# A change to a kernel

A Trainium2 kernel in raw Bass. Each change is traced through the code before it is run; then its result is given, and at the end why.

## The inputs

From the reference program:

~~~python
kernel_name = 'mk_conv_preact_d4_conv_nchw2048_r4_1588b6'
~~~

The reference program's inputs, by name, type and shape:

~~~text
x: float32 [4, 512, 16, 32]
L0_conv_gate_w: float32 [8, 512]
L0_conv_w1: float32 [8, 1024, 512]
L0_conv_w2: float32 [8, 512, 1024]
L0_conv_w3: float32 [8, 1024, 512]
L1_conv_w3: float32 [512, 1, 3]
L1_conv_w7: float32 [512, 1, 7]
L1_conv_w15: float32 [512, 1, 15]
L1_conv_w_mix: float32 [32, 96]
L2_conv_w3: float32 [512, 1, 3]
L2_conv_w7: float32 [512, 1, 7]
L2_conv_w15: float32 [512, 1, 15]
L2_conv_w_mix: float32 [32, 96]
L3_conv_w3: float32 [512, 1, 3]
L3_conv_w7: float32 [512, 1, 7]
L3_conv_w15: float32 [512, 1, 15]
L3_conv_w_mix: float32 [32, 96]
~~~

## The kernel

This version passes the check below. Parts that the changes do not touch are left out, as marked.

~~~python
# ... lines 1 to 6 stand in the diff
TILES = BATCH * QUARTERS
TOKENS = BATCH * SEQ
TOP_K = 2
KD = D // P
KF = F // P
GROUP = SEQ // 32
GROUP_LANES = GROUP // QUARTERS
EPS = 1e-5
MAX_BLOCKS = (TOP_K * TOKENS + E * (P - 1)) // P
COLUMNS = MAX_BLOCKS + 3
VALUES = 3
LANES = 4
PARTS_OF_WEIGHT = 2
LOW = -3.0e38
FREE = 1
LAYERS, HEADS, HD = 3, 16, 32
SCALES = (3, 7, 15)
GROUPS = D // HD
COLS = SEQ
SPAN = GROUP_LANES
SPANS = COLS // SPAN
GROUP_SIZE = GROUP * D
PAIR = 2
LEAD = 4
# ... lines 31 to 33 left out
CHUNKS = 2 * (E - 1)
FILTERS_FREE = 128
# ... lines 36 to 40 left out
def head_runs(h):
# ... lines 42 to 46 left out
            runs.append([s, j, 1, taken])
        taken += windows(s)
# ... lines 49 to 60 stand in the diff
def same_batches(pair, other):
# ... lines 62 to 72 stand in the diff
    _at = RING_AT[-1] + head_windows(HEAD_SEQUENCE[_i - 1][1]) if _i else 0
    if _at + head_windows(_h) > RING:
        _at = 0
    _old = [_n for _n in range(_i)
            if RING_AT[_n] < _at + head_windows(_h) and _at < RING_AT[_n] + head_windows(HEAD_SEQUENCE[_n][1])]
    RING_AT.append(_at)
    RING_AFTER.append(max((_n + 1 for _n, (_layer, _head, _) in enumerate(TASKS)
                           if _old and (_layer, _head) == HEAD_SEQUENCE[_old[-1]]), default=None))
# ... lines 81 to 119 stand in the diff
        def sb(name, shape, dt=f32):
            return ctx.enter_context(nc.sbuf_tensor(name, shape, dt))
# ... lines 122 to 149 stand in the diff
        filter_sb = late_rows[:, 0:4 * LAGS].rearrange("p (i s n) -> p i s n", i=2, s=2)
        taps_sb = late_rows[:, 4 * LAGS:4 * LAGS + CHUNKS * sum(SCALES)].rearrange("p (c k) -> p c k", c=CHUNKS)
        mix_at = 4 * LAGS + CHUNKS * sum(SCALES)
# ... lines 153 to 175 left out
        thresholds = sb("thresholds", [P, TILES])
# ... lines 177 to 179 left out
        restart, totals, running = (
# ... lines 181 to 184 left out
        nblocks = sb("nblocks", [P, 4, E])
        slot_id = sb("slot_id", [P, TOP_K, TILES], i32)
        slot_low = sb("slot_low", [P, TOP_K, TILES])
# ... lines 188 to 194 stand in the diff
        hT_ps = ps("hT_ps", [P, KF, P])
        y_ps = ps("y_ps", [P, 512])
# ... lines 197 to 200 left out
        x_in = [sem(f"x_in{b}") for b in range(BATCH)]
        gate_in = sem("gate_in")
        acc_ready = sem("acc_ready")
        consts = sem("consts")
# ... lines 205 to 207 left out
        stat_ps = sem("stat_ps")
# ... lines 209 to 230 left out
        put_ok = sem("put_ok")
        row_ok = sem("row_ok")
# ... lines 233 to 264 stand in the diff
            eng.dma_start(w13_raw[:, k], w13T[bass.ds(e, 1), k].rearrange("o p t n -> (o p) t n"))\
               .then_inc(w13_in[k], 16)
        def load_w2(eng, e, half):
# ... lines 268 to 288 stand in the diff
                sp.dma_start(rows[:, b * QUARTERS:(b + 1) * QUARTERS, 0:D], x_rows[b]).then_inc(x_in[b], 16)
            for k in range(KD):
                load_w13(sp, 0, k)
            sp.wait_ge(weight_block_ok, PARTS_OF_WEIGHT * TOP_K)
            for half in range(2):
                load_w2(sp, 0, half)
            sp.dma_start(taps_sb, taps).then_inc(taps_in, 16)
            sp.dma_start(mix_sb, mixT).then_inc(taps_in, 16)
            with sp.Fori(1, E) as e:
                for k in range(KD):
                    sp.wait_ge(w13_ok, (e - 1) * KD + k + 1)
                    if k >= 2:
                        sp.wait_ge(w13_in[k - 2], 16 * (e + 1))
                    load_w13(sp, e, k)
                for half in range(2):
                    sp.wait_ge(w2_ok, (e - 1) * 2 + half + 1)
                    sp.wait_ge(w13_in[KD - 2 + half], 16 * (e + 1))
                    load_w2(sp, e, half)
                for i in range(2):
                    wait_apart(sp, filter_ok, e * 2 + (i - 1), sp_passed)
                    for q in range(QUARTERS):
                        sp.dma_start(by_group(q)[:, bass.ds(e * 8 + (4 * i - 8), P // HD)],
                                     filter_sb[:, i].rearrange("p s n -> p (s n)")).then_inc(filters_out, 16)
        @block.gpsimd
        def _(pool):
            steps = [0]
            def step(ins):
                steps[0] += 1
                ins.then_inc(pool_step, 1)
                pool.wait_ge(pool_step, steps[0])
# ... lines 319 to 324 stand in the diff
                                         pattern=[[-GROUP_LANES, P // GROUP_LANES], [0, GROUP_LANES]],
                                         channel_multiplier=1))
# ... lines 327 to 330 left out
            nc.gpsimd.memset(ones, 1.0).then_inc(consts, 1)
# ... lines 332 to 350 left out
            nc.gpsimd.memset(restart[:, :, 0:1], 0.0).then_inc(consts, 1)
            pool.wait_ge(w13_in[KD - 1], 16)
# ... lines 353 to 358 stand in the diff
                wait_apart(pool, fetch_ok, g + 1, passed)
                pool.indirect_dma_start(
                    out=block_row[:, :], out_offset=None, in_=x_by_row,
                    in_offset=bass.IndirectOffsetOnAxis(fetch[:, 0:1].bitcast(u32), 0)).then_inc(row_in, 16)
            def add_block(g):
                wait_apart(pool, added, 16 * (g + 1), y_free)
                nc.gpsimd.tensor_copy(put[:, :], to_row[:, bass.ds(g + 1, 1)]).then_inc(put_ok, 1)
                wait_apart(pool, put_ok, g + 1, passed)
                wait_apart(pool, y_ok, g + 1 + FREE, passed)
                pool.indirect_dma_start(
                    out=acc[:, :], out_offset=bass.IndirectOffsetOnAxis(put[:, 0:1].bitcast(u32), 0),
                    in_=y_row[:, :], in_offset=None, compute_op=ALU.add).then_inc(added, 16)
# ... lines 371 to 377 left out
            def body(e, g, first):
                if isinstance(g, int):
                    return
                pool.wait_ge(xT_done, g + 1)
                fetch_rows(g + 1)
# ... lines 383 to 390 stand in the diff
        @block.scalar
        def _(act):
            act.sem_inc(y_ok, FREE)
            act.dma_start(gate_sb[:, :, :], gate_wT).then_inc(gate_in, 16)
# ... lines 395 to 397 left out
            def copy_gate_xT(b):
                if b >= 2:
                    act.wait_ge(gate_done, b - 1)
                for k in range(KD):
                    act.wait_ge(gxT_ps, KD * b + k + 1)
# ... lines 403 to 447 left out
            def body(e, g, first):
# ... lines 449 to 452 left out
                act.wait_ge(up_done, KD * (g + 1))
# ... lines 454 to 458 left out
                    act.wait_ge(values_ok, 1)
            act.wait_ge(table_ready, 1)
# ... lines 461 to 467 stand in the diff
        @block.vector
        def _(dve):
            steps = [0]
            def step(ins):
                steps[0] += 1
                ins.then_inc(d_step, 1)
                dve.wait_ge(d_step, steps[0])
            def flush():
                dve.wait_ge(d_step, steps[0])
            def count(ins):
                steps[0] += 1
                ins.then_inc(d_step, 1)
# ... lines 480 to 490 left out
            def variance(b):
                dve.wait_ge(stat_ps, 2 * b + 2)
                nc.vector.tensor_scalar(rstd[:, b, 0:1], up_ps[:, 1, b:b + 1], gmv[:, b, 1:2], EPS, ALU.add, ALU.add).then_inc(rooted, 1)
            def normalise(b):
# ... lines 495 to 497 left out
                nc.vector.tensor_scalar(r, r, gmv[:, b, 0:1], rstd[:, b, 2:3], ALU.subtract, ALU.mult).then_inc(normed, 1)
            dve.sem_inc(filters_out, FILTERS_FREE)
# ... lines 500 to 502 left out
                variance(b)
                normalise(b)
# ... lines 505 to 511 stand in the diff
                step(nc.vector.tensor_tensor(eq[:, t, :], source[:, t], best[:, top, t, None].to_broadcast(bc), ALU.is_equal))
                step(nc.vector.tensor_tensor(score[:, t, :], eq[:, t, :], rev[:, None, :].to_broadcast(bc), ALU.mult))
                step(nc.vector.tensor_reduce(best[:, which, t], score[:, t, :], axis=AX.X, op=ALU.max))
                step(nc.vector.tensor_tensor(onehot[:, t], score[:, t, :], best[:, which, t, None].to_broadcast(bc), ALU.is_equal))
            for first_batch, end_batch in ((0, BATCH - 1), (BATCH - 1, BATCH)):
# ... lines 517 to 522 left out
                nc.vector.tensor_tensor(mask[:, t, :], pick1[:, t, :], pick2[:, t, :], ALU.add).then_inc(mask_ready, 1)
# ... lines 524 to 536 left out
            step(nc.vector.tensor_tensor(over[:, :, :], running[:, :, TILES - 1:TILES].to_broadcast([P, E, TILES]),
                                         thresholds[:, None, :].to_broadcast([P, E, TILES]), ALU.is_gt))
            step(nc.vector.tensor_reduce(nblocks[:, 0, :], over[:, :, :], axis=AX.X, op=ALU.add))
# ... lines 540 to 545 stand in the diff
                                         hT_ps[:, 0, :].rearrange("p (i e) -> p i e", e=E), ALU.subtract))
            step(nc.vector.tensor_tensor(both_slots, slot[:, None, :, :].to_broadcast([P, TOP_K, TILES, E]), both_picks, ALU.mult))
            step(nc.vector.tensor_reduce(best[:, 6:8, :], both_slots, axis=AX.X, op=ALU.add))
# ... lines 549 to 553 left out
            for j in range(TOP_K):
                count(nc.vector.tensor_tensor(at_block[:, j], block_row_at[:, None, :].to_broadcast(wide),
                                              slot_base[:, j, :, None].to_broadcast(wide), ALU.is_equal))
                nc.vector.tensor_tensor(place[:, j], slot_row[:, None, :].to_broadcast([P, TILES, P]),
                                        slot_low[:, j, :, None].to_broadcast([P, TILES, P]), ALU.is_equal).then_inc(place_ok, 1)
# ... lines 559 to 568 left out
            def expand_weights():
                for j in range(TOP_K):
                    for v in range(PARTS_OF_WEIGHT):
                        nc.vector.tensor_tensor(weight_block[:, j, :, v, :], at_block[:, j],
                                                weight_part[:, v, j, :, None].bitcast(f32).to_broadcast(wide),
                                                ALU.mult).then_inc(weight_block_ok, 1)
# ... lines 575 to 578 left out
                dve.sem_inc(route_ok, 1)
            def take_targets():
# ... lines 581 to 586 stand in the diff
                step(nc.vector.tensor_copy(row_value[:, 0:2, 1:1 + COLUMNS], lanes[:, 0]))
                step(nc.vector.tensor_tensor(row_value[:, 0:2, 1:1 + COLUMNS], row_value[:, 0:2, 1:1 + COLUMNS], lanes[:, 1], ALU.add))
            def take_weights():
                dve.wait_ge(values_done, 1)
                step(nc.vector.tensor_copy(row_value[:, 2, 1:1 + COLUMNS], y_ps[:, 0:COLUMNS]))
                nc.vector.tensor_tensor(row_value[:, 2, 1:1 + COLUMNS], row_value[:, 2, 1:1 + COLUMNS],
                                        y_ps[:, COLUMNS:2 * COLUMNS], ALU.add).then_inc(values_ok, 1)
            def normalise_rows(g):
                at = slice(g + 1, g + 2) if isinstance(g, int) else bass.ds(g + 1, 1)
                dve.wait_ge(row_in, 16 * (g + 1))
                nc.vector.tensor_scalar(block_row[:, :], block_row[:, :], row_value[:, 0, at], row_value[:, 1, at],
                                        ALU.subtract, ALU.mult).then_inc(row_ok, 1)
# ... lines 599 to 609 left out
            def after_first(e, g0):
# ... lines 611 to 616 left out
                for i in range(2):
                    c = bass.ds(e * 2 + (i - 2), 1)
                    tap = 0
                    for s, k in enumerate(SCALES):
                        at = SCALE_AT[s] + (QUARTERS - 1) * HD
                        last = nc.vector.tensor_tensor(
# ... lines 623 to 636 left out
            def hT_low(g):
                dve.wait_ge(hT_hi_ok, g + 1)
                nc.vector.tensor_tensor(hT_lo[:, :, :], hT_ps[:, :, :], hT_hi[:, :, :].bitcast(f32),
                                        ALU.subtract).then_inc(hT_ok, 1)
# ... lines 641 to 664 left out
            split_w13(0, 0, [1])
            xT_low(0)
# ... lines 667 to 674 stand in the diff
            pe.wait_ge(pool_step, 5)
            def group_means(b):
                pe.wait_ge(averaged, b + 1)
                nc.tensor.matmul(up_ps[:, 0, 2 * b:2 * b + 2], group_mean[:, :], mv[:, b, :], start=True, stop=True).then_inc(stat_ps, 1)
            def group_deviation(b):
                pe.wait_ge(centred, b + 1)
                nc.tensor.matmul(up_ps[:, 1, b:b + 1], group_mean[:, :], dev[:, b, 1:2], start=True, stop=True).then_inc(stat_ps, 1)
            def transpose_batch(b):
                pe.wait_ge(normed, b + 1)
                for k in range(KD):
                    if b:
                        pe.wait_ge(gxT_sb, KD * (b - 1) + k + 1)
                    for q in range(QUARTERS):
                        last = nc.tensor.transpose(gate_banks[k][:, q * P:(q + 1) * P],
                                                   rows[:, b * QUARTERS + q, k * P:(k + 1) * P], ident[:, :])
                    last.then_inc(gxT_ps, 1)
            def gate_product(b, chunks):
                if b and 0 in chunks:
                    pe.wait_ge(logits_T_ok, b)
                for k in chunks:
                    pe.wait_ge(gxT_sb, KD * b + k + 1)
                    last = nc.tensor.matmul(xT_ps[0:E, :], gate_sb[:, k, :], gate_xT[:, b % 2, k, :],
# ... lines 697 to 699 left out
            def transpose_logits(b):
                pe.wait_ge(logits_T_ok, b + 1)
                for q in range(QUARTERS):
                    i = b * QUARTERS + q
                    last = nc.tensor.transpose(logits_bank(b)[:, i * E:(i + 1) * E], logits_T[:, q * P:(q + 1) * P], ident[0:E, 0:E])
# ... lines 705 to 708 left out
            for b in range(BATCH):
# ... lines 710 to 716 left out
                if b + 1 < BATCH:
                    group_deviation(b + 1)
# ... lines 719 to 725 stand in the diff
            def find_rows(j):
                pe.wait_ge(place_ok, j + 1)
                pe.wait_ge(id_block_ok, j + 1)
                for i in range(TILES):
                    last = nc.tensor.matmul(hT_ps[:, 1, 0:COLUMNS], place[:, j, i, :], id_block[:, j, i, :],
                                            start=(j == 0 and i == 0), stop=(j == TOP_K - 1 and i == TILES - 1))
                return last
            def find_lanes(j):
                pe.wait_ge(lane_block_ok, LANES * (j + 1))
                for i in range(TILES):
                    last = nc.tensor.matmul(hT_ps[:, 5:7, :].rearrange("p k n -> p (k n)")[:, 0:LANES * COLUMNS], place[:, j, i, :],
# ... lines 737 to 739 left out
            def find_weights(j):
                pe.wait_ge(weight_block_ok, PARTS_OF_WEIGHT * (j + 1))
                for i in range(TILES):
                    last = nc.tensor.matmul(y_ps[:, 0:PARTS_OF_WEIGHT * COLUMNS], place[:, j, i, :],
# ... lines 744 to 746 left out
            def next_rows(g):
                pe.wait_ge(row_ok, g + 1)
                for k in range(KD):
                    last = nc.tensor.transpose(xT_ps[:, k * P:(k + 1) * P], block_row[:, k * P:(k + 1) * P], ident[:, :])
                last.then_inc(xT_done, 1)
            def down(g, w2_count):
                pe.wait_ge(y_ok, g + FREE)
                pe.wait_ge(w2_ok, w2_count)
                pe.wait_ge(hT_hi_ok, g + 1)
                for k in range(KF):
                    for b in (w2_hi, w2_lo):
                        nc.tensor.matmul(y_ps[:, :], hT_hi[:, k, :], b[:, k, :], start=(k == 0 and b is w2_hi), stop=False)
                pe.wait_ge(hT_ok, g + 1)
                for k in range(KF):
                    last = nc.tensor.matmul(y_ps[:, :], hT_lo[:, k, :], w2_hi[:, k, :], start=False, stop=(k == KF - 1))
                last.then_inc(down_done, 1)
            def body(e, g, first):
                pe.wait_ge(xT_ok, g + 1)
                for k in range(KD):
                    pe.wait_ge(w13_ok, KD * e + (k + 1))
                    for a, b in ((xT_hi, w13_hi), (xT_hi, w13_lo), (xT_lo, w13_hi)):
                        for t, o in ((0, gate_ps), (1, up_ps)):
                            for n in range(2):
                                last = nc.tensor.matmul(o[:, n, :], a[:, k, :], b[:, k, t, n * 512:(n + 1) * 512],
# ... lines 771 to 780 left out
                for k in range(KF):
                    last = nc.tensor.transpose(hT_ps[:, k, :], hidden[:, k * P:(k + 1) * P], ident[:, :])
                last.then_inc(hT_done, 1)
            pe.wait_ge(table_ready, 1)
            find_rows(0)
            find_rows(1).then_inc(ids_done, 1)
            find_lanes(0)
# ... lines 788 to 797 stand in the diff
    begin = (QUARTERS - 1) * HD
    filter_rows = phase_rows[:, begin:begin + CHUNKS * P // HD * 2 * LAGS].rearrange("p (j n) -> p j n", n=LAGS)
    with ExitStack() as ctx:
        def sb(name, shape, dt=f32):
            return ctx.enter_context(nc.sbuf_tensor(name, shape, dt))
# ... lines 803 to 812 stand in the diff
        partial = [sb(f"partial{i}", [P, 2, SPANS]) for i in range(2)]
        mean = sb("mean_c", [P, SPANS])
        msq = sb("msq_c", [P, SPANS])
# ... lines 816 to 822 stand in the diff
        lane_dev = sb("lane_dev", [P, PAIR])
        lane_dev2 = sb("lane_dev2", [P, PAIR])
# ... lines 825 to 835 stand in the diff
        lane_root = sem("lane_root")
        spread = sem("spread")
# ... lines 838 to 849 left out
        stat_step = sem("stat_step")
        rooted = sem("rooted_c")
# ... lines 852 to 858 stand in the diff
            return slice(0, SPANS) if pair is None else slice(pair * SPANS // 2, (pair + 1) * SPANS // 2)
        def batches(pair):
# ... lines 861 to 872 left out
        def _(sp):
            def load_rows(b):
                sp.dma_start(rowed[:, b], acc_rows[b]).then_inc(rows_in[b], 16)
            def load_filters(i):
                l, h = HEAD_SEQUENCE[i]
                if RING_AFTER[i] is not None:
                    sp.wait_ge(head_done, RING_AFTER[i])
                for s, j0, n, taken in head_runs(h):
# ... lines 881 to 893 stand in the diff
                sp.wait_ge(placed, tasks)
                for b in bs:
# ... lines 896 to 905 stand in the diff
                act.wait_ge(lane_step, LANE_STEPS * pair + LANE_VARIANCE)
                nc.scalar.activation(lane_std[:, :], lane_var[:, :], ACT.Sqrt).then_inc(lane_root, 1)
            def take_stream(i):
                j, pair = PIECES[i]
                act.wait_ge(turned, i + 1)
                nc.scalar.activation(stream[:, j, columns(pair)], turn_ps[i % 2][:, columns(pair)], ACT.Copy).then_inc(streamed, 1)
# ... lines 912 to 927 left out
            def place(n):
# ... lines 929 to 931 left out
                for b in batches(pair):
                    last = nc.scalar.activation(rowed[:, b, :, h * HD:(h + 1) * HD],
# ... lines 934 to 967 left out
        def _(dve):
            def lane_steps(pair):
                at = LANE_STEPS * pair
                for b in range(PAIR):
                    dve.wait_ge(rows_in[PAIR * pair + b], 16)
                    for q in range(QUARTERS):
                        nc.vector.bn_stats(bn[:, b, q, :], rowed[:, PAIR * pair + b, q, :]).then_inc(lane_step, 1)
                dve.wait_ge(lane_step, at + PAIR * QUARTERS)
                for b in range(PAIR):
                    nc.vector.bn_aggr(lane[:, b, :], bn[:, b, :, :].rearrange("p q s -> p (q s)")).then_inc(lane_step, 1)
                group = lane_group[:, PAIR * pair:PAIR * (pair + 1), :]
                dve.wait_ge(lane_stat, 2 * pair + 1)
                nc.vector.tensor_copy(group.rearrange("p b s -> p (b s)"), stat_ps[:, 0, 0, 0:2 * PAIR]).then_inc(lane_step, 1)
                dve.wait_ge(lane_step, at + PAIR * QUARTERS + PAIR + 1)
# ... lines 982 to 987 stand in the diff
                                            rowed[:, PAIR * pair + b].rearrange("p q (j d) -> p j q d", d=HD),
                                            group[:, b, 0:1], None, ALU.subtract).then_inc(first_ok, 1)
                dve.wait_ge(lane_stat, 2 * pair + 2)
                nc.vector.scalar_tensor_tensor(lane_var[:, :], stat_ps[:, 1, 0, 0:PAIR], EPS, group[:, :, 1], ALU.add, ALU.add).then_inc(lane_step, 1)
                dve.wait_ge(lane_root, pair + 1)
                nc.vector.reciprocal(lane_rstd[:, PAIR * pair:PAIR * (pair + 1)], lane_std[:, :]).then_inc(lane_step, 1)
            def take_spread(pair):
                dve.wait_ge(spread, pair + 1)
                nc.vector.tensor_copy(rstd[:, spans(pair)], stat_ps[:, 0, 1, spans(pair)]).then_inc(stat_step, 1)
# ... lines 997 to 1023 left out
            def add(n):
# ... lines 1025 to 1030 left out
            def reduce(r, last_task, heads, pair):
# ... lines 1032 to 1035 left out
                nc.vector.tensor_reduce(into[:, 0, spans(pair)],
                                        stream[:, heads.start:heads.stop, columns(pair)].rearrange("p n (g f) -> p g n f", f=SPAN),
                                        axis=AX.XY, op=ALU.add).then_inc(reduced, 1)
                dve.wait_ge(squared, last_task + 1)
                first = SQUARE_AT[heads.start]
                nc.vector.tensor_reduce(into[:, 1, spans(pair)],
                                        squares[:, first:first + len(heads), columns(pair)].rearrange("p n (g f) -> p g n f", f=SPAN),
                                        axis=AX.XY, op=ALU.add).then_inc(reduced, 1)
# ... lines 1044 to 1069 left out
            norm_first(HALVES)
            for i in range(HALVES, len(PIECES)):
# ... lines 1072 to 1079 stand in the diff
                part = PARTS * (l - 1)
                for k in range(EARLY, TAIL):
# ... lines 1082 to 1111 left out
                norm(l, 6)
                for i in range(6, len(PIECES)):
# ... lines 1114 to 1121 stand in the diff
                add(base + k)
        @block.tensor
        def _(pe):
# ... lines 1125 to 1137 left out
            def turn(i):
# ... lines 1139 to 1142 left out
                for b in batches(pair):
                    last = nc.tensor.transpose(turn_ps[i % 2][:, b * P:(b + 1) * P], stream[:, j, b * P:(b + 1) * P], ident[:, :])
                last.then_inc(turned, 1)
            def unturn(n):
# ... lines 1147 to 1151 left out
                for b in batches(pair):
                    last = nc.tensor.transpose(turn_ps[k % 2][:, b * P:(b + 1) * P], stream[:, h, b * P:(b + 1) * P], ident[:, :])
                last.then_inc(unturned, 1)
            def total(l, part):
# ... lines 1156 to 1162 left out
                nc.tensor.matmul(stat_ps[:, 0, :, spans(pair)], whole[:, :], partial[r % 2][:, :, spans(pair)],
                                 start=(part == 0), stop=(part == PARTS - 1), skip_group_check=True).then_inc(totalled, 1)
# ... lines 1165 to 1170 stand in the diff
                bs = batches(pair)
                place = head_ps[n % BANKS][:, columns(pair)].rearrange("p (b n) -> p b n", n=P)
                at = RING_AT[i]
                units = head_units(h)
                for u, (s, j) in enumerate(units):
# ... lines 1176 to 1178 left out
                    for a in range(windows(s)):
# ... lines 1180 to 1188 left out
                        last = nc.tensor.matmul(place, kernel_hi, x_lo, start=False, stop=(u == len(units) - 1 and a == windows(s) - 1))
                    at += windows(s)
                last.then_inc(head_done, 1)
            def between(n, u):
                l, k = divmod(n, LAYER_TASKS)
                if l == 0 and k == 0:
# ... lines 1195 to 1210 stand in the diff
                if l == LAYERS - 1:
                    if u == 1 and k >= 9:
# ... lines 1213 to 1219 stand in the diff
            for i in range(3):
                turn(i)
# ... lines 1222 to 1228 stand in the diff
                            turn(i)
            for m in (2, 1):
                unturn(LAYERS * LAYER_TASKS - m)
_OUT = (BATCH, SEQ, 16, 32)
def kernel(**inputs):
# ... lines 1234 to 1238 left out
    w13T = np.stack([w.transpose(0, 2, 1).reshape(E, KD, P, F) for w in (w1, w3)], axis=3)
    w2T = w2.transpose(0, 2, 1).reshape(E, KF, P, D).transpose(0, 2, 1, 3)
    gate_wT = a["L0_conv_gate_w"].T.reshape(KD, P, E).transpose(1, 0, 2)
    taps = np.zeros((P, CHUNKS, sum(SCALES)), np.float32)
    mixT = np.zeros((P, CHUNKS, len(SCALES), HD), np.float32)
# ... lines 1244 to 1259 left out
~~~

## The check

Each version is built for the chip and then run in the instruction-level simulator with its race detector on. The run must end, and the outputs must be finite and agree with the reference within bounds. A version can fail by a data race, a semaphore race, a deadlock, NaN or inf, wrong values, a read of memory that it has not written, or a refusal by the build. The simulator fills memory that was never written with NaN and refuses most reads of bytes that still belong to an earlier tile.

## Change 1, to the kernel above

~~~diff
--- before.py
+++ after.py
@@ -1,6 +1,7 @@
 import concourse.bass as bass
 from concourse import mybir
 from contextlib import ExitStack
+from dataclasses import dataclass
 P = 128
 BATCH, SEQ, D, F, E = 4, 512, 512, 1024, 8
 QUARTERS = SEQ // P
@@ -49,12 +50,12 @@
     return runs
 def head_windows(h):
     return sum(windows(s) for s, _ in head_units(h))
-HEAD_ORDER = (11, 12, 13, 14, 15, 10, 6, 7, 8, 9, 0, 1, 2, 3, 4, 5)
-LAYER_ORDER = ([(h, pair) for pair in range(2) for h in (11, 12)] + [(h, None) for h in HEAD_ORDER[2:13]]
+HEAD_ORDER = (11, 12, 6, 13, 14, 15, 10, 7, 8, 9, 0, 1, 2, 3, 4, 5)
+LAYER_ORDER = ([(h, pair) for pair in range(2) for h in HEAD_ORDER[:3]] + [(h, None) for h in HEAD_ORDER[3:13]]
                + [(h, pair) for pair in range(2) for h in (3, 4, 5)])
 LAYER_TASKS = len(LAYER_ORDER)
 TAIL = LAYER_TASKS - 6
-EARLY = 4
+EARLY = 6
 TASKS = [(l, h, pair) for l in range(LAYERS) for h, pair in LAYER_ORDER]
 PIECES = [(j, pair) for pair in range(2) for j in range(1, 7)] + [(j, None) for j in (*range(7, GROUPS), 0)]
 HALVES = 6
@@ -62,11 +63,12 @@
     return pair is None or other is None or pair == other
 PIECE_OF = {(j, pair): max(i for i, (group, part) in enumerate(PIECES) if group == j and same_batches(part, pair))
             for j in range(GROUPS) for pair in (0, 1, None)}
+EARLY_AT = {PIECE_OF[8, None]: range(3), PIECE_OF[12, None]: range(3, EARLY)}
 def last_use(l, i):
     j, pair = PIECES[i]
     return max(n for n, (layer, h, part) in enumerate(TASKS)
                if layer == l and same_batches(part, pair) and any(group == j for _, group in head_units(h)))
-RING = 52
+RING = 48
 HEAD_SEQUENCE = [(l, h) for l in range(LAYERS) for h in HEAD_ORDER]
 RING_AT, RING_AFTER, RING_COUNT = [], [], []
 for _i, (_l, _h) in enumerate(HEAD_SEQUENCE):
@@ -81,39 +83,74 @@
     RING_COUNT.append((_l + 1) * len(head_runs(_h)))
 BANKS = 5
 SCALED = 2
-SQUARES = 5
-SQUARE_AT = {h: n for hs in ((11, 12, 13, 14, 15), (6, 7, 8, 9, 10), (0, 1, 2, 3, 4), (5,)) for n, h in enumerate(hs)}
-REDUCTIONS = ((6, range(11, 16), None), (11, range(6, 11), None), (14, range(0, 3), None),
-              (16, range(3, 5), 0), (17, range(5, 6), 0), (19, range(3, 5), 1), (20, range(5, 6), 1))
+SQUARES = 6
+SQUARE_AT = {**{h: h - 10 for h in range(11, 16)}, **{h: h - 6 for h in range(6, 11)}, **{h: h for h in range(5)}, 5: 0}
+REDUCTIONS = ((8, range(11, 16), None), (12, range(6, 11), None), (15, range(0, 3), None),
+              (17, range(3, 5), 0), (18, range(5, 6), 0), (20, range(3, 5), 1), (21, range(5, 6), 1))
 PARTS = len(REDUCTIONS)
 PART_END = (5, 7)
-SQUARE_AFTER = {h: parts for hs, parts in (((11, 12, 13, 14, 15), 0), ((6, 7, 8, 9, 10), 1), ((0, 1, 2, 3, 4), 2), ((5,), 3))
+SQUARE_AFTER = {h: parts for hs, parts in (((6, 11, 12, 13, 14, 15), 0), ((7, 8, 9, 10), 1), ((0, 1, 2, 3, 4), 2), ((5,), 3))
                 for h in hs}
 LANE_STATS, LANE_CENTRED, LANE_VARIANCE, LANE_STEPS = 10, 13, 14, 15
 STAT_FIRST, STAT_VARIANCE, STAT_STEPS = 2, 4, 5
-TURNS = {(2, 1): (9,), (2, 2): (10, 11), (3, 1): (12, 13), (3, 2): (14, 15), (4, 1): (16,), (4, 2): (17, 18),
-         (5, 1): (19,), (5, 2): (20, 21)}
-STORES = ((7, 11, 16, range(BATCH)), (12, 6, 11, range(BATCH)), (18, 0, 6, range(PAIR)),
-          (18, 0, 3, range(PAIR, BATCH)), (21, 3, 6, range(PAIR, BATCH)))
+TURNS = {(3, 1): (9,), (3, 2): (10, 11), (4, 1): (12, 13), (4, 2): (14, 15), (5, 1): (16,), (5, 2): (17, 18),
+         (6, 1): (19,), (6, 2): (20, 21)}
+STORES = ((9, 11, 16, range(BATCH)), (13, 6, 11, range(BATCH)), (19, 0, 6, range(PAIR)),
+          (19, 0, 3, range(PAIR, BATCH)), (22, 3, 6, range(PAIR, BATCH)))
 def build(nc, x, gate_wT, w13T, w2T, taps, mixT, out):
     f32, f32r, i32, u32 = mybir.dt.float32, mybir.dt.float32r, mybir.dt.int32, mybir.dt.uint32
     ALU, ACT, AX = mybir.AluOpType, mybir.ActivationFunctionType, mybir.AxisListType
     acc = nc.dram_tensor("acc", [TOKENS + P, D], f32).ap()
     filters = nc.dram_tensor("filters", [QUARTERS, HD, ROW_OF_FILTERS], f32).ap()
     with ExitStack() as ctx:
-        def sb(name, shape):
-            return ctx.enter_context(nc.sbuf_tensor(name, shape, f32))
+        def sb(name, shape, dt=f32):
+            return ctx.enter_context(nc.sbuf_tensor(name, shape, dt))
+        def sem(name):
+            return ctx.enter_context(nc.semaphore(name))
         ident = sb("ident", [P, P])
         group_mean = sb("group_mean", [P, P])
-        filters_out = ctx.enter_context(nc.semaphore("filters_out"))
-        experts_part(nc, x, gate_wT, w13T, w2T, acc, ident, group_mean, taps, mixT, filters, filters_out)
-        conv_part(nc, acc, out, filters, filters_out, ident, group_mean)
+        whole = sb("whole", [P, P])
+        y_row = sb("y_row", [P, D])
+        to_row = sb("to_row", [P, 1 + COLUMNS], i32)
+        put = sb("put", [P, 1], i32)
+        row_value = sb("row_value", [P, VALUES, 1 + COLUMNS])
+        table = sb("table", [1, E + 1], i32)
+        lasting = Lasting(ident, group_mean, whole, y_row, to_row, put, row_value, table, sem("filters_out"), sem("up_done"),
+                          sem("down_done"), sem("w13_ok"), sem("w2_ok"), sem("added"), sem("sp_passed"), sem("split_zeroed"), sem("pair_end_ok"))
+        block = ctx.enter_context(nc.Block(name="layers"))
+        experts_part(nc, block, ctx, x, gate_wT, w13T, w2T, acc, taps, mixT, filters, lasting)
+        conv_part(nc, block, ctx, acc, out, filters, lasting)
+@dataclass
+class Lasting:
+    ident: object
+    group_mean: object
+    whole: object
+    y_row: object
+    to_row: object
+    put: object
+    row_value: object
+    table: object
+    filters_out: object
+    up_done: object
+    down_done: object
+    w13_ok: object
+    w2_ok: object
+    added: object
+    sp_passed: object
+    split_zeroed: object
+    pair_end_ok: object
+def last_block_of(eng, table, e):
+    return eng.value_load(table[0:1, bass.ds(e, 1)], min_val=0, max_val=MAX_BLOCKS - 1)
 def wait_apart(eng, semaphore, value, counter):
     eng.wait_ge(semaphore, value)
     eng.sem_inc(counter, 1)
-def experts_part(nc, x, gate_wT, w13T, w2T, acc, ident, group_mean, taps, mixT, filters, filters_out):
+def experts_part(nc, block, lasting_ctx, x, gate_wT, w13T, w2T, acc, taps, mixT, filters, lasting):
     f32, f32r, i32, u32 = mybir.dt.float32, mybir.dt.float32r, mybir.dt.int32, mybir.dt.uint32
     ALU, ACT, AX = mybir.AluOpType, mybir.ActivationFunctionType, mybir.AxisListType
+    ident, group_mean, y_row, to_row, put, row_value, table = (
+        lasting.ident, lasting.group_mean, lasting.y_row, lasting.to_row, lasting.put, lasting.row_value, lasting.table)
+    filters_out, up_done, down_done, w13_ok, w2_ok, added, sp_passed = (
+        lasting.filters_out, lasting.up_done, lasting.down_done, lasting.w13_ok, lasting.w2_ok, lasting.added, lasting.sp_passed)
     x_rows = x.rearrange("b (p q) h w -> b p q (h w)", q=QUARTERS)
     x_by_row = x.rearrange("b t h w -> (b t) (h w)")
     with ExitStack() as ctx:
@@ -122,28 +159,24 @@
         def ps(name, shape):
             return ctx.enter_context(nc.psum_tensor(name, shape, f32))
         def sem(name):
-            return ctx.enter_context(nc.semaphore(name))
+            return lasting_ctx.enter_context(nc.semaphore(name))
+        front = sb("front", [P, 2 * KD * 2 * F + KD * P], f32r)
+        w13_hi, w13_lo = (front[:, n * KD * 2 * F:(n + 1) * KD * 2 * F].rearrange("p (k t n) -> p k t n", k=KD, t=2) for n in range(2))
+        xT_hi = front[:, 2 * KD * 2 * F:].rearrange("p (k n) -> p k n", k=KD)
+        rows = sb("rows", [P, TILES, D])
         w13_raw = sb("w13_raw", [P, KD, 2, F])
-        w13_hi = sb("w13_hi", [P, KD, 2, F], f32r)
-        w13_lo = sb("w13_lo", [P, KD, 2, F], f32r)
         w2_raw = sb("w2_raw", [P, KF, D])
         w2_hi = sb("w2_hi", [P, KF, D], f32r)
         w2_lo = sb("w2_lo", [P, KF, D], f32r)
-        rows = sb("rows", [P, TILES, D])
+        hT_hi = sb("hT_hi", [P, KF, P], f32r)
+        hT_lo = sb("hT_lo", [P, KF, P], f32r)
+        xT_lo = sb("xT_lo", [P, KD, P], f32r)
         block_row = sb("block_row", [P, D])
         logits_T = block_row[0:E, :]
-        xT_hi = sb("xT_hi", [P, KD, P], f32r)
-        xT_lo = sb("xT_lo", [P, KD, P], f32r)
         silu = sb("silu", [P, F])
         hidden = sb("hidden", [P, F])
-        hT_hi = sb("hT_hi", [P, KF, P], f32r)
-        hT_lo = sb("hT_lo", [P, KF, P], f32r)
-        y_row = sb("y_row", [P, D])
         from_row = sb("from_row", [P, COLUMNS], i32)
-        to_row = sb("to_row", [P, 1 + COLUMNS], i32)
-        row_value = sb("row_value", [P, VALUES, 1 + COLUMNS])
         fetch = sb("fetch", [P, 1], i32)
-        put = sb("put", [P, 1], i32)
         gate_sb = sb("gate_sb", [P, KD, E])
         early_w2 = w2_raw[:, :, :].rearrange("p k n -> p (k n)")
         late_rows = rows[:, :, :].rearrange("p i n -> p (i n)")
@@ -188,7 +221,9 @@
         slot_base = sb("slot_base", [P, TOP_K, TILES])
         block_row_at = sb("block_row_at", [P, COLUMNS])
         pick_weight = sb("pick_weight", [P, TOP_K, TILES])
-        table = sb("table", [1, E], i32)
+        pair_end_ok = lasting.pair_end_ok
+        pair_over = sb("pair_over", [1, TILES])
+        pair_end = sb("pair_end", [1, 1])
         xT_ps = ps("xT_ps", [P, 512])
         gate_ps = ps("gate_ps", [P, 2, 512])
         up_ps = ps("up_ps", [P, 2, 512])
@@ -233,32 +268,25 @@
         w13_in = [sem(f"w13_in{k}") for k in range(KD)]
         w2_in = [sem(f"w2_in{k}") for k in range(2)]
         w13_hi_ok = sem("w13_hi_ok")
-        w13_ok = sem("w13_ok")
         w2_hi_ok = sem("w2_hi_ok")
-        w2_ok = sem("w2_ok")
         row_in = sem("row_in")
         xT_done = sem("xT_done")
         xT_hi_ok = sem("xT_hi_ok")
         xT_ok = sem("xT_ok")
-        up_done = sem("up_done")
         silu_ok = sem("silu_ok")
         hidden_ok = sem("hidden_ok")
         hT_done = sem("hT_done")
         hT_hi_ok = sem("hT_hi_ok")
         hT_ok = sem("hT_ok")
-        down_done = sem("down_done")
         y_ok = sem("y_ok")
         values_ok = sem("values_ok")
         y_free = sem("y_free")
-        added = sem("added")
         passed = sem("passed")
-        sp_passed = sem("sp_passed")
         taps_in = sem("taps_in")
         filter_zero = sem("filter_zero")
         product_ok = sem("product_ok")
         filter_hi_ok = sem("filter_hi_ok")
         filter_ok = sem("filter_ok")
-        block = ctx.enter_context(nc.Block(name="experts", no_gpsimd_drain=True))
         def by_group(q):
             return filters[q, :, q * HD:q * HD + CHUNKS * P // HD * 2 * LAGS].rearrange("r (a n) -> r a n", n=2 * LAGS)
         def load_w13(eng, e, k):
@@ -268,21 +296,19 @@
             k = slice(half * KF // 2, (half + 1) * KF // 2)
             eng.dma_start(w2_raw[:, k], w2T[bass.ds(e, 1), :, k].rearrange("o p t n -> (o p) t n"))\
                .then_inc(w2_in[half], 16)
-        def last_block_of(eng, e):
-            return eng.value_load(table[0:1, bass.ds(e, 1)], min_val=0, max_val=MAX_BLOCKS - 1)
         def all_blocks(eng, new_expert, body, after_first):
             def one_expert(e, first):
                 if not isinstance(e, int):
                     new_expert(e, first)
                 body(e, first, True)
                 after_first(e, first)
-                last = last_block_of(eng, e)
+                last = last_block_of(eng, table, e)
                 with eng.If(last > first):
                     with eng.Fori(first + 1, last + 1) as g:
                         body(e, g, False)
             one_expert(0, 0)
             with eng.Fori(1, E) as e:
-                one_expert(e, last_block_of(eng, e - 1) + 1)
+                one_expert(e, last_block_of(eng, table, e - 1) + 1)
         @block.sync
         def _(sp):
             for b in range(BATCH):
@@ -319,6 +345,7 @@
             step(nc.gpsimd.memset(ident[:, :], 0.0))
             step(nc.gpsimd.affine_select(out=ident[:, :], in_=ident[:, :], compare_op=ALU.not_equal, fill=1.0,
                                          base=0, pattern=[[-1, P]], channel_multiplier=1))
+            nc.gpsimd.memset(lasting.whole[:, :], 1.0 / GROUP_SIZE).then_inc(consts, 1)
             step(nc.gpsimd.memset(group_mean[:, :], 1.0 / GROUP_LANES))
             blocks = group_mean[:, :].rearrange("p (a c) -> p a c", c=GROUP_LANES)
             step(nc.gpsimd.affine_select(out=blocks, in_=blocks, compare_op=ALU.is_ge, fill=0.0, base=0,
@@ -353,6 +380,9 @@
             pool.dma_start(acc[0:TOKENS, :].rearrange("(p a) n -> p (a n)", p=P),
                            x.rearrange("b (p a) h w -> (b p) (a h w)", a=TOKENS // P)).then_inc(acc_ready, 16)
             pool.dma_start(acc[TOKENS:TOKENS + P, :], pad_row).then_inc(added, 16)
+            def zero_split(pool):
+                leads = front[:, :].rearrange("p (n c) -> p n c", c=LEAD + P)[:, :, 0:LEAD]
+                nc.gpsimd.memset(leads.bitcast(f32), 0.0).then_inc(lasting.split_zeroed, 1)
             def fetch_rows(g):
                 at = slice(g, g + 1) if isinstance(g, int) else bass.ds(g, 1)
                 nc.gpsimd.tensor_copy(fetch[:, :], from_row[:, at]).then_inc(fetch_ok, 1)
@@ -383,8 +413,11 @@
                 with pool.If(g > 1):
                     add_block(g - 2)
             all_blocks(pool, lambda e, g: None, body, lambda e, g: None)
-            g = last_block_of(pool, E - 1)
+            g = last_block_of(pool, table, E - 1)
             add_block(g - 1)
+            wait_apart(pool, up_done, KD * (g + 1), passed)
+            wait_apart(pool, xT_ok, g + 2, passed)
+            zero_split(pool)
             add_block(g)
             pool.wait_ge(added, 16 * (g + 2))
             pool.wait_ge(row_in, 16 * (g + 2))
@@ -461,7 +494,7 @@
             split_w13(0, 0)
             xT_high(0)
             all_blocks(act, split_w13, body, after_first)
-            g = last_block_of(act, E - 1)
+            g = last_block_of(act, table, E - 1)
             weigh_y(g - 1)
             hT_high(g)
             weigh_y(g)
@@ -505,7 +538,7 @@
             for v, of in enumerate((gmv[:, :, 0], rstd[:, :, 2])):
                 step(nc.vector.tensor_copy(lane_part[:, 2 * v], of))
                 count(nc.vector.tensor_tensor(lane_part[:, 2 * v + 1], of, lane_part[:, 2 * v].bitcast(f32), ALU.subtract))
-            dve.wait_ge(consts, 2)
+            dve.wait_ge(consts, 3)
             def pick(source, top, which, onehot, t):
                 bc = [P, t.stop - t.start, E]
                 step(nc.vector.tensor_reduce(best[:, top, t], source[:, t], axis=AX.X, op=ALU.max))
@@ -540,6 +573,7 @@
             step(nc.vector.tensor_tensor_scan(nblocks[:, 1, :], ones[:, 0:E], nblocks[:, 0, :], 0.0, ALU.mult, ALU.add))
             step(nc.vector.tensor_tensor(nblocks[:, 2, :], nblocks[:, 1, :], nblocks[:, 0, :], ALU.subtract))
             nc.vector.tensor_scalar(table[0:1, 0:E], nblocks[0:1, 1, :], 1.0, None, ALU.subtract).then_inc(table_ready, 1)
+            count(nc.vector.tensor_scalar(pair_over[0:1, :], thresholds[0:1, :], running[0:1, E - 1, TILES // 2 - 1:TILES // 2], None, ALU.is_lt))
             step(nc.vector.tensor_scalar(nblocks[:, 3, :], nblocks[:, 2, :], float(P), None, ALU.mult))
             step(nc.vector.tensor_tensor(running[:, :, :], running[:, :, :], nblocks[:, 3, :, None].to_broadcast([P, E, TILES]), ALU.add))
             step(nc.vector.tensor_tensor(slot[:, :, :], running[:, :, :].rearrange("p e i -> p i e"),
@@ -581,6 +615,10 @@
                 step(nc.vector.tensor_scalar(no_row[:, :], row_id[:, :], 0.0, None, ALU.is_equal))
                 step(nc.vector.tensor_scalar(no_row[:, :], no_row[:, :], pad_id[:, :], None, ALU.mult))
                 count(nc.vector.scalar_tensor_tensor(to_row[:, 1:1 + COLUMNS], row_id[:, :], -1.0, no_row[:, :], ALU.add, ALU.add))
+            def take_pair_end():
+                step(nc.vector.tensor_reduce(pair_end[0:1, 0:1], pair_over[0:1, :], axis=AX.X, op=ALU.add))
+                step(nc.vector.tensor_tensor(pair_end[0:1, 0:1], pair_end[0:1, 0:1], nblocks[0:1, 2, E - 1:E], ALU.add))
+                nc.vector.tensor_scalar(table[0:1, E:E + 1], pair_end[0:1, 0:1], 1.0, 16.0, ALU.add, ALU.mult).then_inc(pair_end_ok, 1)
             def take_lanes():
                 dve.wait_ge(lanes_done, 1)
                 lanes = hT_ps[:, 5:7, :].rearrange("p k n -> p (k n)")[:, 0:LANES * COLUMNS].rearrange("p (v h c) -> p h v c", v=2, h=2)
@@ -667,8 +705,9 @@
             split_w13(0, 0, range(2, KD))
             expand_weights()
             take_targets()
+            take_pair_end()
             all_blocks(dve, new_expert, body, after_first)
-            hT_low(last_block_of(dve, E - 1))
+            hT_low(last_block_of(dve, table, E - 1))
         @block.tensor
         def _(pe):
             pe.sem_inc(down_done, FREE)
@@ -719,7 +758,7 @@
                 gate_product(b, range(2, KD))
             transpose_logits(BATCH - 1)
             pe.wait_ge(mask_ready, 2)
-            pe.wait_ge(consts, 1)
+            pe.wait_ge(consts, 2)
             pe.wait_ge(pool_step, 7)
             nc.tensor.matmul(hT_ps[:, 0, :], from_here, mask[:, :, :].rearrange("p i e -> p (i e)"), start=True, stop=True).then_inc(ranks, 1)
             nc.tensor.matmul(hT_ps[:, 4, :], ones, mask[:, :, :].rearrange("p i e -> p (i e)"), start=True, stop=True).then_inc(ranks, 1)
@@ -788,10 +827,11 @@
             find_lanes(1).then_inc(lanes_done, 1)
             next_rows(0)
             all_blocks(pe, lambda e, g: None, body, lambda e, g: None)
-            down(last_block_of(pe, E - 1), 2 * E)
-def conv_part(nc, acc, out, filters, filters_out, ident, group_mean):
+            down(last_block_of(pe, table, E - 1), 2 * E)
+def conv_part(nc, block, lasting_ctx, acc, out, filters, lasting):
     f32, f32r = mybir.dt.float32, mybir.dt.float32r
     ALU, ACT, AX = mybir.AluOpType, mybir.ActivationFunctionType, mybir.AxisListType
+    ident, group_mean, whole, filters_out, table = lasting.ident, lasting.group_mean, lasting.whole, lasting.filters_out, lasting.table
     acc_rows = acc[0:TOKENS, :].rearrange("(b p q) n -> b p q n", p=P, q=QUARTERS)
     out_rows = out.rearrange("b (p q) h w -> b p q (h w)", q=QUARTERS)
     phase_rows = filters.rearrange("q r n -> (q r) n")
@@ -803,10 +843,10 @@
         def ps(name, shape):
             return ctx.enter_context(nc.psum_tensor(name, shape, f32))
         def sem(name):
-            return ctx.enter_context(nc.semaphore(name))
+            return lasting_ctx.enter_context(nc.semaphore(name))
+        split = sb("split", [P, GROUPS, 2, BATCH, LEAD + P], f32r)
+        stream = sb("stream", [P, GROUPS, COLS])
         rowed = sb("rowed", [P, BATCH, QUARTERS, D])
-        stream = sb("stream", [P, GROUPS, COLS])
-        split = sb("split", [P, GROUPS, 2, BATCH, LEAD + P], f32r)
         ring = sb("ring", [P, RING * 2 * P], f32r)
         scaled = [sb(f"scaled{i}", [P, COLS]) for i in range(SCALED)]
         squares = sb("squares", [P, SQUARES, COLS])
@@ -816,7 +856,6 @@
         var = sb("var_c", [P, SPANS])
         std = sb("std_c", [P, SPANS])
         rstd = sb("rstd_c", [P, SPANS])
-        whole = sb("whole", [P, P])
         bn = sb("bn_c", [P, PAIR, QUARTERS, 6])
         lane = sb("lane", [P, PAIR, 2])
         lane_group = sb("lane_group", [P, BATCH, 2])
@@ -825,11 +864,10 @@
         lane_var = sb("lane_var", [P, PAIR])
         lane_std = sb("lane_std", [P, PAIR])
         lane_rstd = sb("lane_rstd", [P, BATCH])
+        stat_ps = ps("stat_ps", [P, 2, 2, SPANS])
+        turn_ps = [ps(f"turn_ps{i}", [P, COLS]) for i in range(2)]
         head_ps = [ps(f"head_ps{i}", [P, COLS]) for i in range(BANKS)]
-        turn_ps = [ps(f"turn_ps{i}", [P, COLS]) for i in range(2)]
-        stat_ps = ps("stat_ps", [P, 2, 2, SPANS])
         rows_in = [sem(f"rows_in{b}") for b in range(BATCH)]
-        zeroed = sem("zeroed")
         ring_in = [sem(f"ring_in{h}") for h in range(HEADS)]
         lane_step = sem("lane_step")
         lane_stat = sem("lane_stat")
@@ -852,7 +890,6 @@
         unturned = sem("unturned")
         placed = sem("placed")
         stored = sem("stored")
-        block = ctx.enter_context(nc.Block(name="convolutions"))
         def columns(pair):
             return slice(0, COLS) if pair is None else slice(pair * COLS // 2, (pair + 1) * COLS // 2)
         def spans(pair):
@@ -881,13 +918,21 @@
                     at, width = (RING_AT[i] + taken) * 2 * P, windows(s) * P
                     sp.dma_start(ring[:, at:at + 2 * n * width].bitcast(f32).rearrange("p (a n) -> p a n", n=width),
                                  filter_rows[:, 2 * (l * GROUPS + j0):2 * (l * GROUPS + j0 + n), SCALE_AT[s]:SCALE_AT[s] + width]).then_inc(ring_in[h], 16)
+            sp.wait_ge(filters_out, FILTERS_FREE + 16 * QUARTERS * CHUNKS)
+            sp.wait_ge(lasting.w2_ok, 2 * E)
+            load_filters(0)
+            sp.wait_ge(lasting.w13_ok, KD * E)
+            sp.wait_ge(lasting.pair_end_ok, 1)
+            wait_apart(sp, lasting.added, sp.value_load(table[0:1, E:E + 1], min_val=16, max_val=16 * (MAX_BLOCKS + 1)), lasting.sp_passed)
             load_rows(0)
             load_rows(1)
-            sp.wait_ge(filters_out, FILTERS_FREE + 16 * QUARTERS * CHUNKS)
-            load_filters(0)
+            last = last_block_of(sp, table, E - 1)
+            wait_apart(sp, lasting.down_done, last + 1 + FREE, lasting.sp_passed)
+            load_filters(1)
+            wait_apart(sp, lasting.added, 16 * (last + 2), lasting.sp_passed)
             load_rows(2)
             load_rows(3)
-            for i in range(1, len(HEAD_SEQUENCE)):
+            for i in range(2, len(HEAD_SEQUENCE)):
                 load_filters(i)
             stores = 0
             for tasks, first, end, bs in STORES:
@@ -896,10 +941,6 @@
                     sp.dma_start(out_rows[b, :, :, first * HD:end * HD], rowed[:, b, :, first * HD:end * HD]).then_inc(stored, 16)
                     stores += 1
             sp.wait_ge(stored, 16 * stores)
-        @block.gpsimd
-        def _(pool):
-            nc.gpsimd.memset(whole[:, :], 1.0 / GROUP_SIZE).then_inc(zeroed, 1)
-            nc.gpsimd.memset(split[:, :, :, :, 0:LEAD].bitcast(f32), 0.0).then_inc(zeroed, 1)
         @block.scalar
         def _(act):
             def lane_roots(pair):
@@ -982,6 +1023,8 @@
                 nc.vector.tensor_tensor(lane_dev[:, :], lane[:, :, 0], group[:, :, 0], ALU.subtract).then_inc(lane_step, 1)
                 dve.wait_ge(lane_step, at + PAIR * QUARTERS + PAIR + 2)
                 nc.vector.tensor_tensor(lane_dev2[:, :], lane_dev[:, :], lane_dev[:, :], ALU.mult).then_inc(lane_step, 1)
+                if pair == 0:
+                    dve.wait_ge(filters_out, FILTERS_FREE + 16 * QUARTERS * CHUNKS)
                 for b in range(PAIR):
                     at = (PAIR * pair + b) * P
                     nc.vector.tensor_scalar(stream[:, :, at:at + P].rearrange("p j (q d) -> p j q d", d=HD),
@@ -1072,8 +1115,8 @@
                 if i + 1 < len(PIECES):
                     norm_first(i + 1)
                 low(0, i)
-                if i == PIECE_OF[12, None]:
-                    for k in range(EARLY):
+                if i in EARLY_AT:
+                    for k in EARLY_AT[i]:
                         add(k)
             for l in range(1, LAYERS):
                 base = (l - 1) * LAYER_TASKS
@@ -1114,8 +1157,8 @@
                     if i + 1 < len(PIECES):
                         norm(l, i + 1)
                     low(l, i)
-                    if i == PIECE_OF[12, None]:
-                        for k in range(EARLY):
+                    if i in EARLY_AT:
+                        for k in EARLY_AT[i]:
                             add(base + LAYER_TASKS + k)
             base = (LAYERS - 1) * LAYER_TASKS
             for k in range(EARLY, LAYER_TASKS):
@@ -1165,6 +1208,8 @@
             def head(n):
                 l, h, pair = TASKS[n]
                 i = HEAD_SEQUENCE.index((l, h))
+                if n == 0:
+                    pe.wait_ge(lasting.split_zeroed, 1)
                 pe.wait_ge(ring_in[h], 16 * RING_COUNT[i])
                 if n >= BANKS:
                     pe.wait_ge(summed, n - BANKS + 1)
@@ -1195,16 +1240,16 @@
                     turn(2 + u)
                 if l == 0 and k == 1 and u == 1:
                     turn(HALVES - 1)
-                if l == 0 and k == 1 and u == 2:
+                if l == 0 and k == 2 and u == 2:
                     lane_means(1, False)
-                if l == 0 and 2 <= k < 6:
+                if l == 0 and 3 <= k < 7:
                     for i in TURNS[k, u]:
                         turn(i)
                 if l < LAYERS - 1 and u == 1:
-                    for part, task in ((0, 9), (1, 14), (2, 17), (3, 18)):
+                    for part, task in ((0, 11), (1, 15), (2, 18), (3, 19)):
                         if k == task:
                             total(l + 1, part)
-                if l < LAYERS - 1 and u == 2 and k == 18:
+                if l < LAYERS - 1 and u == 2 and k == 19:
                     total(l + 1, 4)
                 if l and k == 0:
                     total(l, 4 + u)
@@ -1213,7 +1258,6 @@
                         unturn(n - 2)
                     elif k < 9 and 2 * k + u >= 12:
                         unturn(n - k + (2 * k + u - 12))
-            pe.wait_ge(zeroed, 2)
             lane_means(0, False)
             lane_means(0, True)
             spread_lanes(0)
@@ -1222,7 +1266,7 @@
             for l in range(LAYERS):
                 for k in range(LAYER_TASKS):
                     head(l * LAYER_TASKS + k)
-                    if l == 0 and k == 1:
+                    if l == 0 and k == 2:
                         lane_means(1, True)
                         spread_lanes(1)
                         for i in range(HALVES, HALVES + 3):
~~~

### Trace

1. The hunks in order.
- Import of `dataclass`.
- Head 6 moves to third place in `HEAD_ORDER`. The first six tasks of a layer become heads 11, 12, 6 for pair 0, then for pair 1. `EARLY` goes from 4 to 6, and `EARLY_AT` is new.
- `RING` goes from 52 to 48, `SQUARES` from 5 to 6. `REDUCTIONS`, `TURNS`, `STORES` and `SQUARE_AFTER` are renumbered.
- One `nc.Block` holds both parts. `Lasting` carries tensors and semaphores across, and `whole` moves there.
- Experts' SBUF order changes: `front`, `rows`, `w13_raw`, `w2_raw`, `w2_hi`, `w2_lo`, `hT_hi`, and so on.
- `table` gets E+1 entries; `pair_over`, `pair_end` and `pair_end_ok` are new.
- Pool writes `whole` and zeroes the split leads. The `consts` waits go up by one.
- Conv's SBUF and PSUM order changes. SP gains waits on lasting semaphores, and `zeroed` gives way to `split_zeroed`.
- `between` and `total` task numbers shift.

2. Does the overlay match?
- `front` is 2·4·2·1024 + 512 = 16896 words; `split` is 16·2·4·132 = 16896.
- `rows` is 8192 and `stream` is 8192. `w13_raw` is 8192 and `rowed` is 8192.
- `w2_raw` + `w2_hi` + `w2_lo` is 12288, and `ring` is 48·256 = 12288.
- `squares` (3072) covers `hT_lo`, `xT_lo`, `block_row` and `silu`.

The regions line up, so RING 48 follows from the overlay. The total does not exceed what the experts part needs beyond a few KiB of lasting tensors.

3. Do the consts counts hold? The memset of `whole` is a new increment on Pool ahead of `ones`. PE waited for 1 and now waits for 2; DVE waited for 2 and now waits for 3. Three increments exist. Two increments on one engine come ahead of the PE's wait, and the third comes later in Pool's stream. The waits match.

4. Is the early ring load safe? `load_filters(0)` follows `w2_ok >= 2*E`, when every split of `w2_raw` is complete. If head 11 fits in 16 windows (4096 words), it stays inside `w2_raw`. `load_filters(1)` waits for `down_done >= last + 1 + FREE`. Down runs last + 1 times above the FREE start, so all reads of `w2_hi` and `w2_lo` are over. Closed, given the window counts in step 6.

5. Are the row loads safe? `w13_ok >= KD*E` frees `w13_raw`. `added` receives 16 for the pad row and 16 per block, so `16*(last+2)` is the full count. The first pair's threshold comes from `table[E]` after `pair_end_ok`. It is 16·(pair_end + 1), where pair_end is the number of blocks up to the last one holding a first-pair row. `stream` writes wait for `filters_out`, which frees the late use of `rows`. The leads of 128 segments of 132 words are zeroed through `front` after `up_done` and `xT_ok`, and `head(0)` waits for `split_zeroed`. These accesses are ordered.

6. How large is each head in the ring? The body of `windows` is left out, but the printed geometry fixes it. One column holds QUARTERS = 4 tokens, zero columns stand only in front (LEAD = 4), and window a steps back a columns. A tap of lag L needs 4a + q − q' = L with q − q' ≥ −3. For k = 3, a is at most 5//4 = 1: 2 windows. For k = 7, 9//4 = 2: 3 windows. For k = 15, 17//4 = 4: 5 windows, which is exactly what LEAD allows. Heads take three consecutive units of the 48 (scale, group) units, as the pieces order 1..6 for heads 11, 12 and 6 suggests. Widths are then:
- 11 to 15: 15 each
- 10: 11
- 6 to 9: 9 each
- 5: 8
- 0 to 4: 6 each

The sum is 75 + 11 + 36 + 8 + 30 = 160 = 16·(2+3+5), which agrees.

7. Now `RING_AT` with RING = 48. Layer 0:
- 11 [0,15), 12 [15,30), 6 [30,39)
- 13 would end at 54, so [0,15); 14 [15,30); 15 [30,45)
- 10 [0,11), 7 [11,20), 8 [20,29), 9 [29,38), 0 [38,44)
- 1 would end at 50, so [0,6); 2 [6,12); 3 [12,18); 4 [18,24); 5 [24,32)

The first group of three is disjoint.

8. Layer 1:
- 11 [32,47), 12 [0,15), 6 [15,24), disjoint again
- 13 [24,39), 14 [0,15), 15 [15,30), 10 [30,41)
- 7 [0,9), 8 [9,18), 9 [18,27), 0 [27,33), 1 [33,39), 2 [39,45)
- 3 [0,6), 4 [6,12), 5 [12,20)

9. Layer 2, the last trip: 11 takes [20,35). Head 12 would end at 50 > 48 and wraps to [0,15). Head 6 takes [15,24). Does that overlap something still needed? It overlaps layer 2's own head 11 on [20,24).

10. What does SP then wait for? `_old[-1]` is (2, 11), and `RING_AFTER` takes the maximum n + 1 over its tasks. LAYER_TASKS is 6 + 10 + 6 = 22, so layer 2 starts at task 44: 44 (11, pair 0), 45 (12, 0), 46 (6, 0), 47 (11, 1). The value is 48. SP executes `sp.wait_ge(head_done, 48)` before the DMA of (2, 6).

11. Can `head_done` reach 48? PE runs heads in task order. `head(46)` begins with `pe.wait_ge(ring_in[h], 16 * RING_COUNT[i])` for head 6. Its units share scale 1 and groups 2 to 4, one run per layer, so it asks for 48. Only layers 0 and 1 have delivered: 32. `head_done` stands at 46 and SP needs 48. SP waits on PE, PE waits on SP, and no other engine loads the ring.

12. Did the former order avoid this? With RING 52 and only 11 and 12 sharing the first pair tasks, layer 0 puts 5 at [6,14). Layer 1 has 11 [14,29) and 12 [29,44), and its head 5 ends at 38. Layer 2's 11 wraps to [0,15) and 12 takes [15,30). The two are disjoint in each layer, so the model agrees with the passing run.

13. Remaining places, briefly. The PSUM order maps `stat_ps` to `xT_ps`, `turn_ps` to `gate_ps`, and `head_ps` to `up_ps`, `hT_ps` and `y_ps`. The first use of each is chained behind the row loads or later waits. The squares slot for head 6 is 0 and head 11's is 1, so six slots suffice for heads 6 and 11 to 15.

14. Weighing: the overlay handoffs close under the new waits. The circular wait at task 46 depends on no schedule, only on window counts that LEAD and the tap geometry support. The forecast is a run that stops in layer 2 with SP waiting for `head_done` 48 and PE waiting for head 6's filters.

Verdict before the run: it deadlocks (chance of passing: 10 in 100).

### Result

The version read memory that it had not written, or went out of bounds.

~~~text
RuntimeError: Attempt to read data for sbuf tensor split (id: 50) accessed memory that's potentially conflicting with
  - front (line 158, 
~~~

## Trying a fix

The message, cut after `front (line 158,`, says that a read of `split` met bytes still belonging to `front`. `zero_split` writes the lead columns of 128 segments of 132 words through `front`. The size 16·2·4·132 = 16896 matches, but `split` is another tensor, and the pieces likely write only behind each lead. PE's windows in `head` therefore read leads that no write through `split` claimed. Moving the memset from `split` to `front` set this off. One lasting tensor with two views cures it and keeps the memset before the last `add_block`; a memset in conv's Pool part would come after it. The circular wait of steps 9 to 11 lies later and stays, so placement restarts at 0 for each layer, with RING still 48.

~~~diff
--- before.py
+++ after.py
@@ -74,5 +74,5 @@
 for _i, (_l, _h) in enumerate(HEAD_SEQUENCE):
     _at = RING_AT[-1] + head_windows(HEAD_SEQUENCE[_i - 1][1]) if _i else 0
-    if _at + head_windows(_h) > RING:
+    if _i % HEADS == 0 or _at + head_windows(_h) > RING:
         _at = 0
     _old = [_n for _n in range(_i)
@@ -116,5 +116,6 @@
         row_value = sb("row_value", [P, VALUES, 1 + COLUMNS])
         table = sb("table", [1, E + 1], i32)
-        lasting = Lasting(ident, group_mean, whole, y_row, to_row, put, row_value, table, sem("filters_out"), sem("up_done"),
+        shared = sb("front", [P, 2 * KD * 2 * F + KD * P], f32r)
+        lasting = Lasting(ident, group_mean, whole, y_row, to_row, put, row_value, table, shared, sem("filters_out"), sem("up_done"),
                           sem("down_done"), sem("w13_ok"), sem("w2_ok"), sem("added"), sem("sp_passed"), sem("split_zeroed"), sem("pair_end_ok"))
         block = ctx.enter_context(nc.Block(name="layers"))
@@ -131,4 +132,5 @@
     row_value: object
     table: object
+    front: object
     filters_out: object
     up_done: object
@@ -161,5 +163,5 @@
         def sem(name):
             return lasting_ctx.enter_context(nc.semaphore(name))
-        front = sb("front", [P, 2 * KD * 2 * F + KD * P], f32r)
+        front = lasting.front
         w13_hi, w13_lo = (front[:, n * KD * 2 * F:(n + 1) * KD * 2 * F].rearrange("p (k t n) -> p k t n", k=KD, t=2) for n in range(2))
         xT_hi = front[:, 2 * KD * 2 * F:].rearrange("p (k n) -> p k n", k=KD)
@@ -845,5 +847,5 @@
         def sem(name):
             return lasting_ctx.enter_context(nc.semaphore(name))
-        split = sb("split", [P, GROUPS, 2, BATCH, LEAD + P], f32r)
+        split = lasting.front[:, :].rearrange("p (j s b c) -> p j s b c", j=GROUPS, s=2, b=BATCH)
         stream = sb("stream", [P, GROUPS, COLS])
         rowed = sb("rowed", [P, BATCH, QUARTERS, D])
~~~

`front` is allocated last among the lasting tensors, so every address and the space total stay. Leads and pieces now belong to one tensor. Restarting gives each layer heads 11, 12, 6 at [0,15), [15,30), [30,39), so no load waits for a task that needs it. Layer 1's head 11 waits for `head_done` 20, which needs no layer 1 filters. The risks are a left-out use of `split` that rejects a view, and a race hidden behind the first stop. Chance of passing: 72 in 100.

The patched version deadlocked.

~~~text
DeadlockException: Deadlock detected!
simulate(): machine quiescent with 18 timeline(s) still parked — deadlock:
  core 0 I-2122: parked on SemWait { wait: SyncWait { sync_type: semaphore, id: 201, ant_name: Some("head_done"), wait_mode: sem_ge_imm, wait_value: Some(6), wait_reg: None }, receive_overhead_ns: 0 }
  core 0 I-2302: parked on SemWait { wait: SyncWait { sync_type: semaphore, id: 195, ant_name: Some("turned"), wait_mode: sem_ge_imm, wait_value: Some(17), wait_reg: None }, receive_overhead_ns: 8 }
  core 0 I-2304: parked on DeviceAcquire { device: Engine { engine: Activation, component: WAIT_STAGE }, role: OTHER, parts: DeviceParts { mask: 65535, mode: 0 } }
  core 0 I-2306: parked on DeviceAcquire { device: Engine { engine: Activation, component: WAIT_STAGE }, role: OTHER, parts: DeviceParts { mask: 65535, mode: 0 } }
[cut]
~~~

### A second try, on top of the first

The read through two tensors is gone; a deadlock that it hid shows. The message, cut after four entries, names SP's `head_done` 6 and ACT's `turned` 17, which is `take_stream(16)`. `PIECES` puts group 11 at index 16 and group 12 at 17, and TURNS put `turn(16)` into task 5. PE's `head(5)` first needs `summed` 1, since `n - BANKS + 1` is 1. EARLY_AT has DVE add task 0, head 11, after piece 13, before group 11 is turned and normalised. That add likely waits for group 11's stream: a circle. Adding earlier would also change that piece's input. The former place, after piece 17, will do, and with it turns 9 to 18 are needed before `head(5)`, since `norm_first(18)` precedes the adds. Both EARLY_AT and TURNS must change.

~~~diff
--- before.py
+++ after.py
@@ -64,5 +64,5 @@
 PIECE_OF = {(j, pair): max(i for i, (group, part) in enumerate(PIECES) if group == j and same_batches(part, pair))
             for j in range(GROUPS) for pair in (0, 1, None)}
-EARLY_AT = {PIECE_OF[8, None]: range(3), PIECE_OF[12, None]: range(3, EARLY)}
+EARLY_AT = {PIECE_OF[12, None]: range(EARLY)}
 def last_use(l, i):
     j, pair = PIECES[i]
@@ -94,5 +94,5 @@
 LANE_STATS, LANE_CENTRED, LANE_VARIANCE, LANE_STEPS = 10, 13, 14, 15
 STAT_FIRST, STAT_VARIANCE, STAT_STEPS = 2, 4, 5
-TURNS = {(3, 1): (9,), (3, 2): (10, 11), (4, 1): (12, 13), (4, 2): (14, 15), (5, 1): (16,), (5, 2): (17, 18),
+TURNS = {(3, 1): (9, 10), (3, 2): (11, 12, 13), (4, 1): (14, 15, 16), (4, 2): (17, 18), (5, 1): (), (5, 2): (),
          (6, 1): (19,), (6, 2): (20, 21)}
 STORES = ((9, 11, 16, range(BATCH)), (13, 6, 11, range(BATCH)), (19, 0, 6, range(PAIR)),
~~~

Tasks 3 and 4 now make all ten turns 9 to 18, so DVE can pass piece 17 and give `summed` 1. Task 5 has no turn, so `head_done` 6 follows and the six adds finish; turns 19 to 21 stay in task 6, which needs only `summed` 2. Later layers add after group 12 as before. The risk is a left-out wait in `turn`, `add` or the squares that orders these steps otherwise, or a third fault behind this one. Chance of passing: 66 in 100.

The patched version passed the check.

The run confirms that one tensor under both views ends the refusal, and that `EARLY_AT` and `TURNS` together end the layer 0 deadlock; it was not run on a chip. The patch cures both, giving up the early adds after piece 13. "Both EARLY_AT and TURNS must change" is unproven: neither ran alone, nor did the ring restart, which rests on inferred widths. The wait in `add` is a guess at left-out lines.

## Why change 1 failed

The first rule comes from the check: most reads through one tensor's name of bytes whose last write belongs to another tensor are refused. The kernel before the change was protected by `nc.gpsimd.memset(split[:, :, :, :, 0:LEAD].bitcast(f32), 0.0)`.

The second rule is that of any circular wait. An add placed among the pieces may depend only on turns that PE makes before its first wait for that add. That first wait stands in `head(5)`, because `BANKS` is 5. Before the change the adds came after group 12's piece and turns 9 to 18 came in tasks 2 to 4, so this held. That the add depends on its own group's turn is likely, as its lines are left out.

By the code, a chip would read the same zeros: the memset follows `up_done` and `xT_ok`, and its increment gates `head(0)`. The refused read alone is therefore checker only (not run on a chip), and the shared tensor, which leaves the same bytes written in the same order, only quiets the check. The deadlock of layer 0 is a wait that the program itself sets up, not a rule of the checker. The ring fault below is separate.

The trace in hindsight. Step 5 fell short. It tested only order and closed with "These accesses are ordered", as if equal addresses made a write to `front` count as a write to `split`. The check's stated refusal of bytes that still belong to an earlier tile, beside the removed memset through `split`, would have shown the fault. Step 2's 16896 words recount correctly, but they prove overlap, not ownership.

Step 1 called `TURNS` "renumbered" and `EARLY_AT` "new", and no later step followed them. Setting the index of groups 11 and 12 in `PIECES` (16 and 17) beside the turns made before `head(5)` would have raised the layer 0 deadlock as a likely stop.

Steps 7 to 11 recount consistently on the inferred widths: (2, 11) at [20,35), (2, 6) at [15,24), hence a wait for `head_done` 48. No run tested that circle: the first stopped on the refused read, the second in layer 0, and the patched version restarts the placement in each layer. By the code it is likely.

Step 14 repeated the error of step 5 when it said that "the overlay handoffs close under the new waits". It also ranked wrongly: a wait in layer 2 comes after the first reads of the leads in `head(0)` and after the adds that `head(5)` waits for.

To carry over. When a change overlays one tensor on another's bytes and initialises part of it through the old name, check under which name each byte was last written before its first read under the new one. Ordering and equal addresses do not satisfy this checker. When it also moves work to an earlier place in one engine's stream, check that no engine waits for this work before it has issued what the work needs from that engine.
